# First version of a raw-Bass DLRM tower: one-hot and indirect-DMA embedding lookups, packed pairwise interactions and a three-layer MLP over five engines with hand-placed semaphores

A Trainium2 kernel in raw Bass, reviewed for correctness before it was run.

## The reference

~~~python
import numpy as np
import jax
import jax.numpy as jnp
def _softmax(x, axis=-1):
    return jax.nn.softmax(x, axis=axis)
def _gelu(x):
    return jax.nn.gelu(x, approximate=True)
def _silu(x):
    return jax.nn.silu(x)
def _sigmoid(x):
    return jax.nn.sigmoid(x)
def _layernorm(x, axis=-1, eps=1e-05):
    m = jnp.mean(x, axis=axis, keepdims=True)
    v = jnp.var(x, axis=axis, keepdims=True)
    return (x - m) / jnp.sqrt(v + eps)
def _scatter_add(tgt, idx, src, axis=0):
    return tgt.at[idx].add(src)
def _segment_sum(src, seg, n):
    return jax.ops.segment_sum(src, seg, n)
kernel_name = 'mk_dlrm_tower_d1_rec_r8_993cc0'
def setup_inputs(seed: int=0):
    np.random.seed(seed)
    _w = jnp.asarray
    def _rec_inputs():
        import jax
        import jax.numpy as jnp
        _tk = jax.random.key(seed)
        ids = jnp.stack([jax.random.randint(jax.random.fold_in(_tk, 200 + f), (512,), 0, v, jnp.int32) for f, v in enumerate([1000, 1250, 125000, 1250, 1250, 1000, 12500, 1250, 12500, 12500, 12500, 1000, 1250, 1250, 1250, 12500, 1000, 1000, 1250, 1000, 1000, 1000, 1250, 12500, 12500, 1000])], axis=1)
        tbl_0 = 0.05 * jax.random.normal(jax.random.fold_in(_tk, 500 + 0), (1000, 128), jnp.float32)
        tbl_1 = 0.05 * jax.random.normal(jax.random.fold_in(_tk, 500 + 1), (1250, 128), jnp.float32)
        tbl_2 = 0.05 * jax.random.normal(jax.random.fold_in(_tk, 500 + 2), (125000, 128), jnp.float32)
        tbl_3 = 0.05 * jax.random.normal(jax.random.fold_in(_tk, 500 + 3), (1250, 128), jnp.float32)
        tbl_4 = 0.05 * jax.random.normal(jax.random.fold_in(_tk, 500 + 4), (1250, 128), jnp.float32)
        tbl_5 = 0.05 * jax.random.normal(jax.random.fold_in(_tk, 500 + 5), (1000, 128), jnp.float32)
        tbl_6 = 0.05 * jax.random.normal(jax.random.fold_in(_tk, 500 + 6), (12500, 128), jnp.float32)
        tbl_7 = 0.05 * jax.random.normal(jax.random.fold_in(_tk, 500 + 7), (1250, 128), jnp.float32)
        tbl_8 = 0.05 * jax.random.normal(jax.random.fold_in(_tk, 500 + 8), (12500, 128), jnp.float32)
        tbl_9 = 0.05 * jax.random.normal(jax.random.fold_in(_tk, 500 + 9), (12500, 128), jnp.float32)
        tbl_10 = 0.05 * jax.random.normal(jax.random.fold_in(_tk, 500 + 10), (12500, 128), jnp.float32)
        tbl_11 = 0.05 * jax.random.normal(jax.random.fold_in(_tk, 500 + 11), (1000, 128), jnp.float32)
        tbl_12 = 0.05 * jax.random.normal(jax.random.fold_in(_tk, 500 + 12), (1250, 128), jnp.float32)
        tbl_13 = 0.05 * jax.random.normal(jax.random.fold_in(_tk, 500 + 13), (1250, 128), jnp.float32)
        tbl_14 = 0.05 * jax.random.normal(jax.random.fold_in(_tk, 500 + 14), (1250, 128), jnp.float32)
        tbl_15 = 0.05 * jax.random.normal(jax.random.fold_in(_tk, 500 + 15), (12500, 128), jnp.float32)
        tbl_16 = 0.05 * jax.random.normal(jax.random.fold_in(_tk, 500 + 16), (1000, 128), jnp.float32)
        tbl_17 = 0.05 * jax.random.normal(jax.random.fold_in(_tk, 500 + 17), (1000, 128), jnp.float32)
        tbl_18 = 0.05 * jax.random.normal(jax.random.fold_in(_tk, 500 + 18), (1250, 128), jnp.float32)
        tbl_19 = 0.05 * jax.random.normal(jax.random.fold_in(_tk, 500 + 19), (1000, 128), jnp.float32)
        tbl_20 = 0.05 * jax.random.normal(jax.random.fold_in(_tk, 500 + 20), (1000, 128), jnp.float32)
        tbl_21 = 0.05 * jax.random.normal(jax.random.fold_in(_tk, 500 + 21), (1000, 128), jnp.float32)
        tbl_22 = 0.05 * jax.random.normal(jax.random.fold_in(_tk, 500 + 22), (1250, 128), jnp.float32)
        tbl_23 = 0.05 * jax.random.normal(jax.random.fold_in(_tk, 500 + 23), (12500, 128), jnp.float32)
        tbl_24 = 0.05 * jax.random.normal(jax.random.fold_in(_tk, 500 + 24), (12500, 128), jnp.float32)
        tbl_25 = 0.05 * jax.random.normal(jax.random.fold_in(_tk, 500 + 25), (1000, 128), jnp.float32)
        _rk = jax.random.fold_in(_tk, 7)
        r_dense_features = -0.000520686 + 1.00062 * jax.random.normal(jax.random.fold_in(_rk, 101), (512, 128), jnp.float32)
        W_top1 = 0.0405887 * jax.random.normal(jax.random.fold_in(_tk, 801), (607, 512), jnp.float32)
        W_top2 = 0.0441942 * jax.random.normal(jax.random.fold_in(_tk, 802), (512, 256), jnp.float32)
        W_top3 = 0.0625 * jax.random.normal(jax.random.fold_in(_tk, 803), (256, 1), jnp.float32)
        b_top1 = jnp.zeros((512,), jnp.float32)
        b_top2 = jnp.zeros((256,), jnp.float32)
        return (r_dense_features, ids, tbl_0, tbl_1, tbl_2, tbl_3, tbl_4, tbl_5, tbl_6, tbl_7, tbl_8, tbl_9, tbl_10, tbl_11, tbl_12, tbl_13, tbl_14, tbl_15, tbl_16, tbl_17, tbl_18, tbl_19, tbl_20, tbl_21, tbl_22, tbl_23, tbl_24, tbl_25, W_top1, b_top1, W_top2, b_top2, W_top3)
    r_dense_features, ids, tbl_0, tbl_1, tbl_2, tbl_3, tbl_4, tbl_5, tbl_6, tbl_7, tbl_8, tbl_9, tbl_10, tbl_11, tbl_12, tbl_13, tbl_14, tbl_15, tbl_16, tbl_17, tbl_18, tbl_19, tbl_20, tbl_21, tbl_22, tbl_23, tbl_24, tbl_25, W_top1, b_top1, W_top2, b_top2, W_top3 = _rec_inputs()
    def _L0_rec_setup():
        import jax, jax.numpy as jnp
        import numpy as np
        F = 26
        N = F + 1
        _TRIU_I, _TRIU_J = np.triu_indices(N, k=1)
        key = jax.random.key(seed)
        k1, k2 = jax.random.split(key)
        B, D = (2048, 128)
        dense_features = jax.random.normal(k1, (B, D), dtype=jnp.float32)
        sparse_features = jax.random.normal(k2, (B, F, D), dtype=jnp.float32)
        return {'dense_features': dense_features, 'sparse_features': sparse_features}
    _L0_rec_all = _L0_rec_setup()
    _L0_rec_in = {k: v for k, v in _L0_rec_all.items() if k in ()}
    del _L0_rec_all
    return {'r_dense_features': r_dense_features, 'ids': ids, 'tbl_0': tbl_0, 'tbl_1': tbl_1, 'tbl_2': tbl_2, 'tbl_3': tbl_3, 'tbl_4': tbl_4, 'tbl_5': tbl_5, 'tbl_6': tbl_6, 'tbl_7': tbl_7, 'tbl_8': tbl_8, 'tbl_9': tbl_9, 'tbl_10': tbl_10, 'tbl_11': tbl_11, 'tbl_12': tbl_12, 'tbl_13': tbl_13, 'tbl_14': tbl_14, 'tbl_15': tbl_15, 'tbl_16': tbl_16, 'tbl_17': tbl_17, 'tbl_18': tbl_18, 'tbl_19': tbl_19, 'tbl_20': tbl_20, 'tbl_21': tbl_21, 'tbl_22': tbl_22, 'tbl_23': tbl_23, 'tbl_24': tbl_24, 'tbl_25': tbl_25, 'W_top1': W_top1, 'b_top1': b_top1, 'W_top2': W_top2, 'b_top2': b_top2, 'W_top3': W_top3}
def reference(r_dense_features, ids, tbl_0, tbl_1, tbl_2, tbl_3, tbl_4, tbl_5, tbl_6, tbl_7, tbl_8, tbl_9, tbl_10, tbl_11, tbl_12, tbl_13, tbl_14, tbl_15, tbl_16, tbl_17, tbl_18, tbl_19, tbl_20, tbl_21, tbl_22, tbl_23, tbl_24, tbl_25, W_top1, b_top1, W_top2, b_top2, W_top3):
    import jax
    import jax.numpy as jnp
    def _L0_rec_ref(dense_features, sparse_features):
        import jax, jax.numpy as jnp
        import numpy as np
        F = 26
        N = F + 1
        _TRIU_I, _TRIU_J = np.triu_indices(N, k=1)
        combined = jnp.concatenate([dense_features[:, None, :], sparse_features], axis=1)
        interactions = jnp.einsum('bnd,bmd->bnm', combined, combined)
        interactions_flat = interactions[:, _TRIU_I, _TRIU_J]
        return jnp.concatenate([dense_features, interactions_flat], axis=1)
    e = jnp.stack([tbl_0[ids[:, 0]], tbl_1[ids[:, 1]], tbl_2[ids[:, 2]], tbl_3[ids[:, 3]], tbl_4[ids[:, 4]], tbl_5[ids[:, 5]], tbl_6[ids[:, 6]], tbl_7[ids[:, 7]], tbl_8[ids[:, 8]], tbl_9[ids[:, 9]], tbl_10[ids[:, 10]], tbl_11[ids[:, 11]], tbl_12[ids[:, 12]], tbl_13[ids[:, 13]], tbl_14[ids[:, 14]], tbl_15[ids[:, 15]], tbl_16[ids[:, 16]], tbl_17[ids[:, 17]], tbl_18[ids[:, 18]], tbl_19[ids[:, 19]], tbl_20[ids[:, 20]], tbl_21[ids[:, 21]], tbl_22[ids[:, 22]], tbl_23[ids[:, 23]], tbl_24[ids[:, 24]], tbl_25[ids[:, 25]]], axis=1)
    z = _L0_rec_ref(r_dense_features, e)
    z = z.reshape(z.shape[0], -1)
    h = jnp.concatenate([z, r_dense_features], axis=1)
    h = jnp.maximum(h @ W_top1 + b_top1, 0.0)
    h = jnp.maximum(h @ W_top2 + b_top2, 0.0)
    y = h @ W_top3
    return y
_drawn_inputs = setup_inputs
def setup_inputs(seed=0):
    import zlib
    import numpy as np
    out = dict(_drawn_inputs(seed))
    spreads = {'b_top1': (0.0, 0.1), 'b_top2': (0.0, 0.1)}
    factors = {}
    for name, (base, spread) in spreads.items():
        noise = np.random.default_rng([zlib.crc32(name.encode()), seed]).standard_normal(out[name].shape)
        drawn = base * np.exp(spread * noise) if base else spread * noise
        out[name] = jnp.asarray(drawn.astype(out[name].dtype))
    for name, factor in factors.items():
        out[name] = (out[name] * factor).astype(out[name].dtype)
    return out
~~~

## The kernel

A first version; none has passed the check yet.

The kernel computes the whole recommendation tower for 512 samples in four tiles of 128. Six 1000-row tables are looked up on the tensor engine as one-hot matmuls over a three-way bf16 split, and the other twenty tables are gathered by indirect DMA and transposed into `xt`. Four samples share each Gram matmul. The diagonal blocks are copied out, transposed into upper-triangle order and fed with the dense features through the MLP. PSUM evacuation is divided between the vector and scalar engines, and the next tile's transposes fill the gaps.

~~~python
from contextlib import ExitStack
import concourse.bass as bass
from concourse import mybir
F32 = mybir.dt.float32
BF16 = mybir.dt.bfloat16
F16 = mybir.dt.float16
I32 = mybir.dt.int32
ALU = mybir.AluOpType
ACT = mybir.ActivationFunctionType
P = 128
LOOKUP = [0, 16, 17, 19, 20, 21]
BANK = 512
SLOTS = 32
PACK = P // SLOTS
FILL_GROUPS = 3
def gather_groups(n_tables):
    groups = []
    for f in range(n_tables):
        if f in LOOKUP:
            continue
        if groups and groups[-1][-1] == f - 1 and len(groups[-1]) < BANK // P:
            groups[-1].append(f)
        else:
            groups.append([f])
    return sorted(groups, key=lambda g: -len(g))
def build(nc, dense, ids, ids_by_table, tables, W1, b1, W2, b2, W3, out):
    B, D = dense.shape
    NF = len(tables)
    N = NF + 1
    TILES = B // P
    PACKS = P // PACK
    PAIRS = N * (N - 1) // 2
    NCH = 3
    CH = PAIRS // NCH
    H1, H2 = W1.shape[1], W2.shape[1]
    K1, K2 = H1 // P, H2 // P
    GROUPS = gather_groups(NF)
    NG = len(GROUPS)
    GATHERED = [f for g in GROUPS for f in g]
    COL = {f: i for i, f in enumerate(GATHERED)}
    NL = len(LOOKUP)
    ROWS = tables[LOOKUP[0]].shape[0]
    RCH = -(-ROWS // P)
    RP = ROWS // RCH
    RING = 3
    CBANK = BANK // P
    CB = -(-(N - 1) // CBANK)
    GB = PACKS // CBANK
    ZUSES = CB + 1
    NC = K1 + K2 + K2
    assert CH * NCH == PAIRS and RP * RCH == ROWS and ZUSES % 2 == 0 and PACKS == SLOTS
    pair_at = [c * N - c * (c + 1) // 2 for c in range(N)]
    with ExitStack() as ctx:
        def sb(name, shape, dt):
            return ctx.enter_context(nc.sbuf_tensor(name, shape, dt))
        def banks(name, n):
            return [ctx.enter_context(nc.psum_tensor(f"{name}{i}", [P, BANK], F32)) for i in range(n)]
        def sem(name):
            return ctx.enter_context(nc.semaphore(name))
        ident = sb("ident", [P, P], F32)
        idx = sb("idx", [P, TILES, NF], I32)
        emb = sb("emb", [P, 2, len(GATHERED), D], F32)
        dense_sb = sb("dense_sb", [P, TILES, D], F32)
        xt = sb("xt", [P, B, SLOTS], F32)
        dense_t = sb("dense_t", [P, B], F32)
        rowid_i = sb("rowid_i", [P, RCH], I32)
        rowid = sb("rowid", [P, RCH], F32)
        want_i = sb("want_i", [RP, NL, B], I32)
        want = sb("want", [RP, NL, B], F16)
        table = sb("table", [RP, NL, RCH * D], F32)
        part = [sb(f"part{k}", [RP, RING, RCH * D], BF16) for k in range(3)]
        hot = sb("hot", [RP, RING, RCH, B], BF16)
        gram = sb("gram", [P, N - 1, PACKS], F32)
        z = sb("z", [PACKS, PACK, PAIRS], F32)
        zt = sb("zt", [CH, NCH, P], F32)
        w1a = sb("w1a", [P, H1], F32)
        w1z = sb("w1z", [CH, NCH, H1], F32)
        w1d = sb("w1d", [P, H1], F32)
        w2 = sb("w2", [P, K1, H2], F32)
        small = sb("small", [NC, P], F32)
        cols = sb("cols", [P, NC], F32)
        h1 = sb("h1", [P, K1, P], F32)
        h2 = sb("h2", [P, K2, P], F32)
        y = sb("y", [1, B], F32)
        tr_ps = banks("tr_ps", 2)
        gram_ps = banks("gram_ps", 2)
        sp_ps = banks("sp_ps", 2)
        mm_ps = banks("mm_ps", 2)
        b1_col, b2_col, w3_col = cols[:, 0:K1], cols[:, K1:K1 + K2], cols[:, K1 + K2:NC]
        s_idx = sem("s_idx")
        s_want = sem("s_want")
        s_dense = sem("s_dense")
        s_small = sem("s_small")
        s_w1 = sem("s_w1")
        s_w2 = sem("s_w2")
        s_out = sem("s_out")
        s_table = [sem(f"s_table{o}") for o in range(NL)]
        s_emb = [[sem(f"s_emb{t}_{g}") for g in range(NG)] for t in range(TILES)]
        s_zero = sem("s_zero")
        s_ident = sem("s_ident")
        s_iota = sem("s_iota")
        s_pad = sem("s_pad")
        s_rowid = sem("s_rowid")
        s_cast = sem("s_cast")
        s_part0 = sem("s_part0")
        s_rest = sem("s_rest")
        s_part1 = sem("s_part1")
        s_part2 = sem("s_part2")
        s_look = sem("s_look")
        s_lcopy = sem("s_lcopy")
        s_tr = sem("s_tr")
        s_trv = sem("s_trv")
        s_tra = sem("s_tra")
        s_gram = sem("s_gram")
        s_gv = sem("s_gv")
        s_ga = sem("s_ga")
        s_sp = sem("s_sp")
        s_spv = sem("s_spv")
        s_spa = sem("s_spa")
        s_l1 = sem("s_l1")
        s_l2 = sem("s_l2")
        s_l3 = sem("s_l3")
        s_h1v = sem("s_h1v")
        s_h1a = sem("s_h1a")
        s_h2v = sem("s_h2v")
        s_h2a = sem("s_h2a")
        s_y = sem("s_y")
        FIRST = 2
        NLC = min(NL, NG)
        def tr_use(t, g):
            return FIRST + t * NG + g
        def group_to_xt(copy, t, g):
            n, f = len(GROUPS[g]), GROUPS[g][0] + 1
            return copy(xt[:, t * P:(t + 1) * P, f:f + n].rearrange("p s f -> p f s"),
                        tr_ps[tr_use(t, g) % 2][:, 0:n * P].rearrange("p (f s) -> p f s", f=n))
        def gram_to_sb(copy, t, q, j):
            quad = slice(j * SLOTS, (j + 1) * SLOTS)
            src = gram_ps[(t * GB + q) % 2][quad, :].rearrange("p (i n) -> p i n", i=CBANK)
            return copy(gram[quad, :, q * CBANK:(q + 1) * CBANK].rearrange("p c i -> p i c"),
                        src[:, :, j * (N - 1):(j + 1) * (N - 1)])
        def column_to_z(copy, t, c):
            u = t * ZUSES + c // CBANK
            src = sp_ps[u % 2][0:PACKS, (c % CBANK) * P:(c % CBANK + 1) * P].rearrange("p (j r) -> p j r", j=PACK)
            return copy(z[:, :, pair_at[c]:pair_at[c] + N - 1 - c], src[:, :, c + 1:N])
        block = ctx.enter_context(nc.Block())
        @block.sync
        def _(sp):
            sp.dma_start(idx[:], ids.rearrange("(t p) f -> p t f", p=P)).then_inc(s_idx, 16)
            full = RP // 16 * 16
            for o in range(NL):
                rows = tables[LOOKUP[o]].rearrange("(p c) d -> p (c d)", c=RCH)
                sp.dma_start(table[0:full, o, :], rows[0:full]).then_inc(s_table[o], 16)
                sp.dma_start(table[full:RP, o, :], rows[full:RP]).then_inc(s_table[o], 16)
                if o == 0:
                    sp.dma_start(dense_sb[:], dense.rearrange("(t p) d -> p t d", p=P)).then_inc(s_dense, 16)
                    sp.dma_start(small[0:K1, :], b1.rearrange("(k p) -> k p", p=P)).then_inc(s_small, 16)
                    sp.dma_start(small[K1:K1 + K2, :], b2.rearrange("(k p) -> k p", p=P)).then_inc(s_small, 16)
                    sp.dma_start(small[K1 + K2:NC, :],
                                 W3.rearrange("(k p) o -> k (p o)", p=P)).then_inc(s_small, 16)
            sp.dma_start(w1a[:], W1[0:D, :]).then_inc(s_w1, 16)
            sp.dma_start(w1d[:], W1[D + PAIRS:2 * D + PAIRS, :]).then_inc(s_w1, 16)
            sp.dma_start(w1z[:], W1[D:D + PAIRS, :].rearrange("(k p) n -> p k n", p=CH)).then_inc(s_w1, 16)
            sp.dma_start(w2[:], W2.rearrange("(k p) n -> p k n", p=P)).then_inc(s_w2, 16)
            sp.wait_ge(s_y, TILES)
            sp.dma_start(out.rearrange("b o -> o b"), y[:]).then_inc(s_out, 16)
            sp.wait_ge(s_out, 16)
        @block.gpsimd
        def _(pool):
            nc.gpsimd.memset(ident[:], 0.0).then_inc(s_zero, 1)
            nc.gpsimd.iota(rowid_i[:], pattern=[[1, RCH]], base=0, channel_multiplier=RCH).then_inc(s_iota, 1)
            pool.wait_ge(s_zero, 1)
            nc.gpsimd.affine_select(out=ident[:], in_=ident[:], compare_op=ALU.not_equal, fill=1.0, base=0,
                                    pattern=[[-1, P]], channel_multiplier=1).then_inc(s_ident, 1)
            pool.wait_ge(s_idx, 16)
            for t in range(TILES):
                for g, group in enumerate(GROUPS):
                    if t >= 2:
                        pool.wait_ge(s_tr, tr_use(t - 2, g) + 1)
                    for f in group:
                        nc.gpsimd.indirect_dma_start(
                            out=emb[:, t % 2, COL[f], :], out_offset=None, in_=tables[f],
                            in_offset=bass.IndirectOffsetOnAxis(ap=idx[:, t, f:f + 1], axis=0),
                        ).then_inc(s_emb[t][g], 16)
        @block.tensor
        def _(pe):
            def inputs():
                pe.wait_ge(s_ident, 1)
                pe.wait_ge(s_dense, 16)
                for t in range(TILES):
                    last = nc.tensor.transpose(tr_ps[0][:, t * P:(t + 1) * P], dense_sb[:, t, :], ident[:])
                last.then_inc(s_tr, 1)
                pe.wait_ge(s_small, 48)
                nc.tensor.transpose(tr_ps[1][:, 0:NC], small[:], ident[0:NC, 0:NC]).then_inc(s_tr, 1)
            def lookup(o):
                pe.wait_ge(s_part2, o + 1)
                pe.wait_ge(s_part1, o + 1)
                if o >= 2:
                    pe.wait_ge(s_lcopy, o - 1)
                for c in range(RCH):
                    for k in range(3):
                        last = nc.tensor.matmul(mm_ps[o % 2][:, 0:B], part[k][:, o % RING, c * D:(c + 1) * D],
                                                hot[:, o % RING, c, :], start=(c == 0 and k == 0),
                                                stop=(c == RCH - 1 and k == 2))
                last.then_inc(s_look, 1)
            def group(t, g):
                u = tr_use(t, g)
                pe.wait_ge(s_emb[t][g], 16 * len(GROUPS[g]))
                pe.wait_ge(s_tra if u % 2 else s_trv, u // 2)
                for i, f in enumerate(GROUPS[g]):
                    last = nc.tensor.transpose(tr_ps[u % 2][:, i * P:(i + 1) * P], emb[:, t % 2, COL[f], :],
                                               ident[:])
                last.then_inc(s_tr, 1)
            def gram_bank(t, q):
                u = t * GB + q
                if u >= 2:
                    pe.wait_ge(s_gv, u - 1)
                    pe.wait_ge(s_ga, u - 1)
                for i in range(CBANK):
                    s = t * P + (q * CBANK + i) * PACK
                    last = nc.tensor.matmul(
                        gram_ps[u % 2][:, i * P:i * P + PACK * (N - 1)].rearrange("p (s n) -> p s n", s=PACK),
                        xt[:, s:s + PACK, :].rearrange("p s n -> p (s n)"), xt[:, s:s + PACK, 0:N - 1],
                        start=True, stop=True)
                last.then_inc(s_gram, 1)
            def gram_tile(t):
                u = tr_use(t, NG - 1)
                pe.wait_ge(s_trv, u // 2 + 1 if u % 2 == 0 else (u - 1) // 2 + 1)
                pe.wait_ge(s_tra, (u + 1) // 2)
                pe.wait_ge(s_lcopy, NL)
                pe.wait_ge(s_pad, 1)
                for q in range(GB):
                    gram_bank(t, q)
            def spread(t):
                pe.wait_ge(s_gv, GB * (t + 1))
                pe.wait_ge(s_ga, GB * (t + 1))
                for b in range(CB):
                    u = t * ZUSES + b
                    pe.wait_ge(s_spa if u % 2 else s_spv, u // 2)
                    for c in range(b * CBANK, min(N - 1, (b + 1) * CBANK)):
                        last = nc.tensor.transpose(sp_ps[u % 2][0:PACKS, (c % CBANK) * P:(c % CBANK + 1) * P],
                                                   gram[:, c, :], ident[:])
                    last.then_inc(s_sp, 1)
            def pairs(t):
                u = t * ZUSES + CB
                pe.wait_ge(s_spv, (u + 1) // 2)
                pe.wait_ge(s_spa, u // 2)
                for k in range(NCH):
                    for j in range(PACK):
                        at = k * P + j * PACKS
                        last = nc.tensor.transpose(sp_ps[u % 2][0:CH, at:at + PACKS],
                                                   z[:, j, k * CH:(k + 1) * CH], ident[0:PACKS, 0:PACKS])
                last.then_inc(s_sp, 1)
            def layer1_dense(t):
                if t == 0:
                    pe.wait_ge(s_w1, 48)
                    pe.wait_ge(s_lcopy, NL)
                else:
                    pe.wait_ge(s_h1v, t)
                    pe.wait_ge(s_h1a, t)
                for m in range(K1):
                    for w in (w1a, w1d):
                        nc.tensor.matmul(mm_ps[0][:, m * P:(m + 1) * P], w[:, m * P:(m + 1) * P],
                                         dense_t[:, t * P:(t + 1) * P], start=(m == 0 and w is w1a),
                                         stop=False, skip_group_check=True)
            def layer1_pairs(t):
                pe.wait_ge(s_spa, (t + 1) * ZUSES // 2)
                for m in range(K1):
                    for k in range(NCH):
                        last = nc.tensor.matmul(mm_ps[0][:, m * P:(m + 1) * P], w1z[:, k, m * P:(m + 1) * P],
                                                zt[:, k, :], start=False, stop=(k == NCH - 1),
                                                skip_group_check=True)
                last.then_inc(s_l1, 1)
            def layer2(t):
                if t == 0:
                    pe.wait_ge(s_w2, 16)
                else:
                    pe.wait_ge(s_y, t)
                pe.wait_ge(s_h1v, t + 1)
                pe.wait_ge(s_h1a, t + 1)
                for m in range(K2):
                    for k in range(K1):
                        last = nc.tensor.matmul(mm_ps[1][:, m * P:(m + 1) * P], w2[:, k, m * P:(m + 1) * P],
                                                h1[:, k, :], start=(k == 0), stop=(k == K1 - 1))
                last.then_inc(s_l2, 1)
            def layer3(t):
                pe.wait_ge(s_h2v, t + 1)
                pe.wait_ge(s_h2a, t + 1)
                for k in range(K2):
                    last = nc.tensor.matmul(mm_ps[1][0:1, K2 * P:(K2 + 1) * P], w3_col[:, k:k + 1],
                                            h2[:, k, :], start=(k == 0), stop=(k == K2 - 1))
                last.then_inc(s_l3, 1)
            inputs()
            for o in range(NL):
                lookup(o)
                if o < NG:
                    group(0, o)
            for g in range(NL, NG):
                group(0, g)
            for t in range(TILES):
                more = list(range(FILL_GROUPS)) if t + 1 < TILES else []
                gram_tile(t)
                layer1_dense(t)
                spread(t)
                if more:
                    group(t + 1, more.pop(0))
                pairs(t)
                if more:
                    group(t + 1, more.pop(0))
                layer1_pairs(t)
                if more:
                    group(t + 1, more.pop(0))
                layer2(t)
                layer3(t)
                if t + 1 < TILES:
                    for g in range(FILL_GROUPS, NG):
                        group(t + 1, g)
        @block.vector
        def _(dve):
            def rows():
                dve.wait_ge(s_iota, 1)
                nc.vector.tensor_copy(rowid[:], rowid_i[:]).then_inc(s_rowid, 1)
                dve.wait_ge(s_rowid, 1)
            def build(o):
                dve.wait_ge(s_part0, o + 1)
                if o >= RING:
                    dve.wait_ge(s_look, o - RING + 1)
                tab = table[:, o, :]
                nc.vector.tensor_tensor(tab, tab, part[0][:, o % RING, :], ALU.subtract).then_inc(s_rest, 1)
                dve.wait_ge(s_cast, o + 1)
                for c in range(RCH):
                    nc.vector.tensor_scalar(hot[:, o % RING, c, :], want[:, o, :], rowid[0:RP, c:c + 1], None,
                                            ALU.is_equal)
                dve.wait_ge(s_part1, o + 1)
                nc.vector.tensor_tensor(part[2][:, o % RING, :], tab, part[1][:, o % RING, :],
                                        ALU.subtract).then_inc(s_part2, 1)
            def dense_copy():
                dve.wait_ge(s_tr, 1)
                nc.vector.tensor_copy(xt[:, :, 0], tr_ps[0][:, 0:B])
                nc.vector.tensor_copy(dense_t[:], tr_ps[0][:, 0:B]).then_inc(s_trv, 1)
            def group_copy(t, g):
                u = tr_use(t, g)
                if u % 2 == 0:
                    dve.wait_ge(s_tr, u + 1)
                    group_to_xt(nc.vector.tensor_copy, t, g).then_inc(s_trv, 1)
            def gram_copy(t):
                for q in range(GB):
                    dve.wait_ge(s_gram, t * GB + q + 1)
                    for j in range(PACK // 2):
                        last = gram_to_sb(nc.vector.tensor_copy, t, q, j)
                    last.then_inc(s_gv, 1)
            def spread_copy(t):
                for b in range(0, CB, 2):
                    dve.wait_ge(s_sp, t * ZUSES + b + 1)
                    for c in range(b * CBANK, min(N - 1, (b + 1) * CBANK)):
                        last = column_to_z(nc.vector.tensor_copy, t, c)
                    last.then_inc(s_spv, 1)
            def relu(out_, in_, bias):
                return nc.vector.tensor_scalar(out_, in_, bias, 0.0, ALU.add, ALU.max)
            def layer1_relu(t):
                if t == 0:
                    dve.wait_ge(s_tra, 1)
                dve.wait_ge(s_l1, t + 1)
                for m in range(K1 // 2):
                    last = relu(h1[:, m, :], mm_ps[0][:, m * P:(m + 1) * P], b1_col[:, m:m + 1])
                last.then_inc(s_h1v, 1)
            def layer2_relu(t):
                dve.wait_ge(s_l2, t + 1)
                for m in range(K2 // 2):
                    last = relu(h2[:, m, :], mm_ps[1][:, m * P:(m + 1) * P], b2_col[:, m:m + 1])
                last.then_inc(s_h2v, 1)
            nc.vector.memset(xt[:, :, N:SLOTS], 0.0).then_inc(s_pad, 1)
            rows()
            build(0)
            dense_copy()
            for o in range(NL):
                if o + 1 < NL:
                    build(o + 1)
                if o < NG:
                    group_copy(0, o)
            for g in range(NL, NG):
                group_copy(0, g)
            for t in range(TILES):
                more = list(range(FILL_GROUPS)) if t + 1 < TILES else []
                gram_copy(t)
                spread_copy(t)
                if more:
                    group_copy(t + 1, more.pop(0))
                if more:
                    group_copy(t + 1, more.pop(0))
                layer1_relu(t)
                if more:
                    group_copy(t + 1, more.pop(0))
                layer2_relu(t)
                if t + 1 < TILES:
                    for g in range(FILL_GROUPS, NG):
                        group_copy(t + 1, g)
        @block.scalar
        def _(act):
            def cast(o):
                if o == 0:
                    act.wait_ge(s_want, 16)
                nc.scalar.copy(want[:, o, :], want_i[:, o, :]).then_inc(s_cast, 1)
            def build(o):
                act.wait_ge(s_table[o], 32)
                if o >= RING:
                    act.wait_ge(s_look, o - RING + 1)
                nc.scalar.copy(part[0][:, o % RING, :], table[:, o, :]).then_inc(s_part0, 1)
                cast(o)
                act.wait_ge(s_rest, o + 1)
                nc.scalar.copy(part[1][:, o % RING, :], table[:, o, :]).then_inc(s_part1, 1)
            def lookup_copy(o):
                act.wait_ge(s_look, o + 1)
                nc.scalar.copy(xt[:, :, LOOKUP[o] + 1], mm_ps[o % 2][:, 0:B]).then_inc(s_lcopy, 1)
            def group_copy(t, g):
                u = tr_use(t, g)
                if u % 2 == 1:
                    act.wait_ge(s_tr, u + 1)
                    group_to_xt(nc.scalar.copy, t, g).then_inc(s_tra, 1)
            def gram_copy(t):
                for q in range(GB):
                    act.wait_ge(s_gram, t * GB + q + 1)
                    for j in range(PACK // 2, PACK):
                        last = gram_to_sb(nc.scalar.copy, t, q, j)
                    last.then_inc(s_ga, 1)
            def spread_copy(t):
                for b in range(1, CB, 2):
                    act.wait_ge(s_sp, t * ZUSES + b + 1)
                    for c in range(b * CBANK, min(N - 1, (b + 1) * CBANK)):
                        last = column_to_z(nc.scalar.copy, t, c)
                    last.then_inc(s_spa, 1)
            def pairs_copy(t):
                u = t * ZUSES + CB
                act.wait_ge(s_sp, u + 1)
                nc.scalar.copy(zt[:].rearrange("p k (q j) -> p k j q", j=PACK),
                               sp_ps[u % 2][0:CH, 0:NCH * P].rearrange("p (k j q) -> p k j q", k=NCH, j=PACK)
                               ).then_inc(s_spa, 1)
            def relu(out_, in_, bias):
                return nc.scalar.activation(out_, in_, ACT.Relu, bias=bias)
            def layer1_relu(t):
                act.wait_ge(s_l1, t + 1)
                for m in range(K1 // 2, K1):
                    last = relu(h1[:, m, :], mm_ps[0][:, m * P:(m + 1) * P], b1_col[:, m:m + 1])
                last.then_inc(s_h1a, 1)
            def layer2_relu(t):
                act.wait_ge(s_l2, t + 1)
                for m in range(K2 // 2, K2):
                    last = relu(h2[:, m, :], mm_ps[1][:, m * P:(m + 1) * P], b2_col[:, m:m + 1])
                last.then_inc(s_h2a, 1)
            def result(t):
                act.wait_ge(s_l3, t + 1)
                nc.scalar.copy(y[0:1, t * P:(t + 1) * P], mm_ps[1][0:1, K2 * P:(K2 + 1) * P]).then_inc(s_y, 1)
            for o in range(NL):
                act.dma_start(want_i[:, o, :], ids_by_table[LOOKUP[o]].partition_broadcast(RP)
                              ).then_inc(s_want, 16)
            act.wait_ge(s_want, 16 * NL)
            build(0)
            act.wait_ge(s_tr, 2)
            nc.scalar.copy(cols[:], tr_ps[1][:, 0:NC]).then_inc(s_tra, 1)
            act.wait_ge(s_tra, 1)
            for o in range(NL):
                if o + 1 < NL:
                    build(o + 1)
                lookup_copy(o)
                if o < NG:
                    group_copy(0, o)
            for g in range(NL, NG):
                group_copy(0, g)
            for t in range(TILES):
                more = list(range(FILL_GROUPS)) if t + 1 < TILES else []
                gram_copy(t)
                spread_copy(t)
                if more:
                    group_copy(t + 1, more.pop(0))
                pairs_copy(t)
                if more:
                    group_copy(t + 1, more.pop(0))
                layer1_relu(t)
                if more:
                    group_copy(t + 1, more.pop(0))
                layer2_relu(t)
                result(t)
                if t + 1 < TILES:
                    for g in range(FILL_GROUPS, NG):
                        group_copy(t + 1, g)
N_TABLES = 26
def kernel(**inputs):
    import numpy as np
    import concourse.bacc as bacc
    from concourse.bass_utils import run_bass_kernel_spmd
    nc = bacc.Bacc("TRN2", target_bir_lowering=False, num_devices=1)
    names = ["r_dense_features", "ids"] + [f"tbl_{f}" for f in range(N_TABLES)]
    names += ["W_top1", "b_top1", "W_top2", "b_top2", "W_top3"]
    arrays = {name: np.ascontiguousarray(inputs[name]) for name in names}
    arrays["ids_by_table"] = np.ascontiguousarray(arrays["ids"].T)
    aps = {name: nc.dram_tensor(f"in_{name}", a.shape, mybir.dt.from_np(a.dtype), kind="ExternalInput").ap()
           for name, a in arrays.items()}
    out = nc.dram_tensor("out", (arrays["ids"].shape[0], 1), F32, kind="ExternalOutput").ap()
    build(nc, aps["r_dense_features"], aps["ids"], aps["ids_by_table"],
          [aps[f"tbl_{f}"] for f in range(N_TABLES)],
          aps["W_top1"], aps["b_top1"], aps["W_top2"], aps["b_top2"], aps["W_top3"], out)
    r = run_bass_kernel_spmd(nc, [{f"in_{name}": a for name, a in arrays.items()}], core_ids=[0])
    return r.results[0]["out"]
~~~

## The check

The check is the build for the chip, then a run in the instruction-level simulator with its race detector on. The run must end, and the outputs must be finite and agree with the reference within bounds. The ways it can end:

A. it passes
B. a data race: two accesses to the same memory (SBUF, PSUM or DRAM) that nothing orders, a PSUM bank conflict among them
C. a semaphore race: a wait that different increments can meet, or an increment or clear that is not ordered with a wait and can change what the wait sees
D. deadlock or hang: instructions wait on each other for ever, whether the build finds the cycle, the simulator stops, or the run times out
E. NaN or inf turns up in an output or on the way
F. wrong values: finite, but they differ from the reference by more than the check allows
G. a read of memory that was never written or still holds another tile's data, or an access out of bounds
H. the build refuses the kernel: no space, an operand or instruction that the hardware rules do not allow, or a check of the builder such as low-precision accumulation
I. the chip stops the program with an error

## The review, before the run

Numbers used: B=512, N=27, TILES=4, PAIRS=351=3·117, RP·RCH=125·8=1000, NG=6, GB=8, CB=7, ZUSES=8.

**Space.** The SBUF tensors sum to about 207,600 bytes per partition, against roughly 212,992 usable. It is tight but fits. PSUM is exactly eight banks, and there are about 66 semaphores.

**Lookup path.**
- ACT writes `part[0]`, and DVE waits on `s_part0` before subtracting in place. ACT waits on `s_rest` before `part[1]`, and DVE waits on `s_part1` before `part[2]`. This also orders DVE's own reread of `tab`.
- Ring slots are reused only after `s_look >= o-2`, on both ACT and DVE.
- `mm_ps[o % 2]` reuse waits on `s_lcopy >= o-1`.
- Ids up to 999 are exact in fp16. `rowid = 8p+c` matches the "(p c) d" table layout.

**Transpose banks.** Use u leaves `s_tr` at u+1. Even uses drain on DVE and odd uses on ACT, and PE waits for `u // 2`. For the last group of tile 0, u=7, so the Gram stage needs `s_trv>=4` and `s_tra>=4`, which is four uses of each parity. `emb` is overwritten only after `tr_use(t - 2, g) + 1`.

**Gram.** Bank u waits for both copiers at u-1. DVE reads partitions 0–63 and ACT reads 64–127 of one bank, so the quadrants differ. Columns 104–127 of each block are never written and never read. Pad slots 27–31 are zeroed and guarded by `s_pad`.

**Spread and pairs.** Each tile adds four to `s_spv` (b=0,2,4,6) and four to `s_spa` (b=1,3,5 plus the pair copy). This matches `u // 2`, `(u + 1) // 2` and `(t + 1) * ZUSES // 2`. `pair_at` gives 0, 26, 51, the triu order. Sample `q*4+j` agrees between `gram`, `z` and `zt`. Reuse of `gram`, `z` and `zt` in the next tile is ordered through PE program order.

**MLP accumulation.** In layer 1 one `start` clears the bank's bits. The other column blocks overwrite first and then add, so the single start is right. Layer 2 groups close before the next start. W1 rows split as 0:128, 128:479 and 479:607, matching the concatenation. `h1`, `h2` and `y` are guarded by `s_l1`, `s_l2` and `s_y`.

**Semaphores.** Compute semaphores have one producer each. Shared DMA semaphores are waited at their full sums (32, 48, 96, 16·len). The later `act.wait_ge(s_want, 16)` is redundant because the wait for 96 precedes it.

**Deadlock.** Following PE, DVE and ACT through o=0..5 and one tile iteration shows no wait that needs a later instruction of the waiter. Pool's waits name transposes from two tiles earlier.

**Least trusted place: the ReLU evacuations.** DVE's `layer1_relu` executes `dve.wait_ge(s_l1, t + 1)` and reads `mm_ps[0]` columns 0–255. ACT's version executes `act.wait_ge(s_l1, t + 1)` and reads columns 256–511 of the same bank, on all 128 partitions.

One PE increment releases both, and nothing orders one against the other. `layer2_relu` repeats this on `mm_ps[1]`, with DVE on columns 0–127 and ACT on 128–255, both released by `s_l2`.

The bytes are disjoint, but the bank and quadrants are the same. The Trainium skill, "PSUM — Partial Sum Buffer", states that two engines on one bank and quadrant collide even when both only read and the columns are disjoint. It adds that colliding reads mostly return wrong data.

Everywhere else the kernel avoids this: `tr_ps` and `sp_ps` have one reading engine per bank, and `gram_ps` is split by quadrant. Here no line closes the suspicion. Whether the check sees it depends on whether the race detector counts read against read. If it does not, the rest looks clean. Giving each engine its own bank, or making one wait for the other, would remove it.

**Other residual risk.** Little SBUF is left for builder constants, and operand rules such as the int32-to-fp16 ACT copy could be refused.

Chances: A 41, B 44, C 3, D 2, E 1, F 2, G 2, H 4, I 1.

Forecast: B

## The result

The version failed with a data race.

~~~text
PsumBankConflict: PSUM bank conflict (core 0): Activation READ(mm_ps0) and the earlier DVE READ(mm_ps0) both use PSUM bank 6, partitions 0-31, and nothing orders them: the earlier instruction is DVE instruction #100 and engine Activation is only synchronized with DVE instructions through #97. Two engines may not access one 2048-byte PSUM bank within the same 32-partition quadrant at the same time, reads included and whether or not their bytes overlap (here partitions 0-127 on DVE and 0-127 on Activation): the bank is one single-ported RAM per partition and the hardware does not arbitrate. On trn2 the NEFF runs to completion and NRT reports TRAINIUM_NC_ERROR_TYPE_PSUM_COLLISION (NRT_EXEC_COMPLETED_WITH_ERR, code 1004), a colliding read can return corrupted data and a colliding Activation or DVE write is mostly dropped; measured for every pairing of a PE write, an Activation read or write and a DVE read or write in one block, clean across quadrants and across banks. Order the two with a semaphore wait, or put them on different banks. (neuron-cc's scheduler fences such pairs, in a pass concourse does not run; Tile serializes the accesses to each PSUM bank.)
Prior Instruction I-1330 : DVE TensorScalarPtr out=[dt.float32@h1_set+128:[[512, 128], [1, 128]]] in=[dt.float32@mm_ps0_set+128:[[512, 128], [1, 128]], dt.float32@cols_set+1:[[8, 128], [1, 1]], 0] op0=AluOpType.add reverse0=False op1=AluOpType.max reverse1=False apply_transpose=False is_tensor_scalar_addr=False is_scalar_tensor_tensor=False is_tensor_tensor_scan=False negate_second_output=False  update:S[s_h1v]++1
Current Instruction I-1598 : ACT Activation wait:S[s_l1]>=1 out=[dt.float32@h1_set+256:[[512, 128], [1, 128]]] in=[dt.float32@mm_ps0_set+256:[[512, 128], [1, 128]], dt.float32@cols_set+2:[[8, 128], [1, 1]], 1, 0] func=ActivationFunctionType.Relu 
~~~

## The repair

A later version passed the same check. Against the failing version:

~~~diff
--- before.py
+++ after.py
@@ -48,7 +48,7 @@
     GB = PACKS // CBANK
     ZUSES = CB + 1
     NC = K1 + K2 + K2
-    assert CH * NCH == PAIRS and RP * RCH == ROWS and ZUSES % 2 == 0 and PACKS == SLOTS
+    assert CH * NCH == PAIRS and RP * RCH == ROWS and ZUSES % 2 == 0 and PACKS == SLOTS and K2 == 2
     pair_at = [c * N - c * (c + 1) // 2 for c in range(N)]
     with ExitStack() as ctx:
         def sb(name, shape, dt):
@@ -129,6 +129,11 @@
         NLC = min(NL, NG)
         def tr_use(t, g):
             return FIRST + t * NG + g
+        def layer1_ps(m):
+            return mm_ps[m // (K1 // 2)][:, m % (K1 // 2) * P:(m % (K1 // 2) + 1) * P]
+        def layer2_ps(m):
+            return mm_ps[m][:, 0:P]
+        layer3_ps = mm_ps[1][0:1, P:2 * P]
         def group_to_xt(copy, t, g):
             n, f = len(GROUPS[g]), GROUPS[g][0] + 1
             return copy(xt[:, t * P:(t + 1) * P, f:f + n].rearrange("p s f -> p f s"),
@@ -255,38 +260,36 @@
                     pe.wait_ge(s_w1, 48)
                     pe.wait_ge(s_lcopy, NL)
                 else:
-                    pe.wait_ge(s_h1v, t)
-                    pe.wait_ge(s_h1a, t)
+                    pe.wait_ge(s_y, t)
                 for m in range(K1):
                     for w in (w1a, w1d):
-                        nc.tensor.matmul(mm_ps[0][:, m * P:(m + 1) * P], w[:, m * P:(m + 1) * P],
-                                         dense_t[:, t * P:(t + 1) * P], start=(m == 0 and w is w1a),
+                        nc.tensor.matmul(layer1_ps(m), w[:, m * P:(m + 1) * P],
+                                         dense_t[:, t * P:(t + 1) * P],
+                                         start=(m % (K1 // 2) == 0 and w is w1a),
                                          stop=False, skip_group_check=True)
             def layer1_pairs(t):
                 pe.wait_ge(s_spa, (t + 1) * ZUSES // 2)
                 for m in range(K1):
                     for k in range(NCH):
-                        last = nc.tensor.matmul(mm_ps[0][:, m * P:(m + 1) * P], w1z[:, k, m * P:(m + 1) * P],
+                        last = nc.tensor.matmul(layer1_ps(m), w1z[:, k, m * P:(m + 1) * P],
                                                 zt[:, k, :], start=False, stop=(k == NCH - 1),
                                                 skip_group_check=True)
                 last.then_inc(s_l1, 1)
             def layer2(t):
                 if t == 0:
                     pe.wait_ge(s_w2, 16)
-                else:
-                    pe.wait_ge(s_y, t)
                 pe.wait_ge(s_h1v, t + 1)
                 pe.wait_ge(s_h1a, t + 1)
                 for m in range(K2):
                     for k in range(K1):
-                        last = nc.tensor.matmul(mm_ps[1][:, m * P:(m + 1) * P], w2[:, k, m * P:(m + 1) * P],
+                        last = nc.tensor.matmul(layer2_ps(m), w2[:, k, m * P:(m + 1) * P],
                                                 h1[:, k, :], start=(k == 0), stop=(k == K1 - 1))
                 last.then_inc(s_l2, 1)
             def layer3(t):
                 pe.wait_ge(s_h2v, t + 1)
                 pe.wait_ge(s_h2a, t + 1)
                 for k in range(K2):
-                    last = nc.tensor.matmul(mm_ps[1][0:1, K2 * P:(K2 + 1) * P], w3_col[:, k:k + 1],
+                    last = nc.tensor.matmul(layer3_ps, w3_col[:, k:k + 1],
                                             h2[:, k, :], start=(k == 0), stop=(k == K2 - 1))
                 last.then_inc(s_l3, 1)
             inputs()
@@ -361,12 +364,12 @@
                     dve.wait_ge(s_tra, 1)
                 dve.wait_ge(s_l1, t + 1)
                 for m in range(K1 // 2):
-                    last = relu(h1[:, m, :], mm_ps[0][:, m * P:(m + 1) * P], b1_col[:, m:m + 1])
+                    last = relu(h1[:, m, :], layer1_ps(m), b1_col[:, m:m + 1])
                 last.then_inc(s_h1v, 1)
             def layer2_relu(t):
                 dve.wait_ge(s_l2, t + 1)
                 for m in range(K2 // 2):
-                    last = relu(h2[:, m, :], mm_ps[1][:, m * P:(m + 1) * P], b2_col[:, m:m + 1])
+                    last = relu(h2[:, m, :], layer2_ps(m), b2_col[:, m:m + 1])
                 last.then_inc(s_h2v, 1)
             nc.vector.memset(xt[:, :, N:SLOTS], 0.0).then_inc(s_pad, 1)
             rows()
@@ -439,16 +442,16 @@
             def layer1_relu(t):
                 act.wait_ge(s_l1, t + 1)
                 for m in range(K1 // 2, K1):
-                    last = relu(h1[:, m, :], mm_ps[0][:, m * P:(m + 1) * P], b1_col[:, m:m + 1])
+                    last = relu(h1[:, m, :], layer1_ps(m), b1_col[:, m:m + 1])
                 last.then_inc(s_h1a, 1)
             def layer2_relu(t):
                 act.wait_ge(s_l2, t + 1)
                 for m in range(K2 // 2, K2):
-                    last = relu(h2[:, m, :], mm_ps[1][:, m * P:(m + 1) * P], b2_col[:, m:m + 1])
+                    last = relu(h2[:, m, :], layer2_ps(m), b2_col[:, m:m + 1])
                 last.then_inc(s_h2a, 1)
             def result(t):
                 act.wait_ge(s_l3, t + 1)
-                nc.scalar.copy(y[0:1, t * P:(t + 1) * P], mm_ps[1][0:1, K2 * P:(K2 + 1) * P]).then_inc(s_y, 1)
+                nc.scalar.copy(y[0:1, t * P:(t + 1) * P], layer3_ps).then_inc(s_y, 1)
             for o in range(NL):
                 act.dma_start(want_i[:, o, :], ids_by_table[LOOKUP[o]].partition_broadcast(RP)
                               ).then_inc(s_want, 16)
~~~

## Which parts matter

Each of these was run through the same check:

- only the part of the repair at lines 51 to 132 (from `assert CH * NCH == PAIRS and RP * RCH == ROWS and ZUSES % 2 == 0 and P`) of the failing version: failed with a data race, as before
- the repair without its part at lines 258 to 269 (from `pe.wait_ge(s_h1v, t)`) of the failing version: gave wrong values ("output 0 (512, 1): relative error 8.569e-01 (under 2e-2 is asked for); farthest at (472, 0): 0.3776198625564575 for -0.3471307158470154")
- the repair without its part at lines 276 to 282 (from `else:`) of the failing version: gave wrong values ("output 0 (512, 1): relative error 1.726e+00 (under 2e-2 is asked for); farthest at (110, 0): 1.395961880683899 for 0.10920003056526184")
- the repair without its part at lines 289 to 364 (from `last = nc.tensor.matmul(mm_ps[1][0:1, K2 * P:(K2 + 1) * P], w3_col[:, `) of the failing version: gave wrong values ("output 0 (512, 1): relative error 2.906e+00 (under 2e-2 is asked for); farthest at (337, 0): -2.03924560546875 for 0.6984461545944214")
- the repair without its part at lines 369 to 442 (from `last = relu(h2[:, m, :], mm_ps[1][:, m * P:(m + 1) * P], b2_col[:, m:m`) of the failing version: failed with a data race, as before
- the repair without its part at lines 447 to 451 (from `last = relu(h2[:, m, :], mm_ps[1][:, m * P:(m + 1) * P], b2_col[:, m:m`) of the failing version: gave wrong values ("output 0 (512, 1): relative error 1.011e+00 (under 2e-2 is asked for); farthest at (337, 0): -0.08270605653524399 for 0.6984461545944214")

## Why

**The fault.** Layer 1 puts all four 128-column output blocks in one PSUM bank, `mm_ps[0]`, and two engines drain it. DVE's `layer1_relu` loops over `range(K1 // 2)` and reads columns 0–255. ACT's loops over `range(K1 // 2, K1)` and reads columns 256–511.

Both wait on `s_l1 >= t + 1`; DVE's extra `dve.wait_ge(s_tra, 1)` at t=0 covers ACT's early copy into `cols`, not this read. A single PE increment, `last.then_inc(s_l1, 1)`, therefore releases both, and neither read waits for the other. Each read covers all 128 partitions, so they share every quadrant of the bank, and disjoint columns do not separate them.

**The numbers in the message.** The banks are allocated in the order `tr_ps` 0–1, `gram_ps` 2–3, `sp_ps` 4–5, `mm_ps` 6–7, so `mm_ps0` is bank 6. The ACT wait is `S[s_l1]>=1`, so this is t=0. Counting DVE instructions from 1:

- The pad memset and the `rowid` copy are 2.
- Six `build` calls of 10 reach 62.
- `dense_copy` reaches 64, and the even uses of tile 0's groups (g=0, 2, 4) reach 67.
- `gram_copy(0)` adds 8·2 and reaches 83.
- `spread_copy(0)` adds 4+4+4+2 and reaches 97.
- `group_copy(1, 0)` is 98, and the two ReLUs are 99 and 100.

The last spread copy, #97, is ordered before ACT: `pairs(0)` waits on `s_spv >= 4`, and PE's later `s_l1` carries that to ACT. Nothing carries #98–#100 to ACT before its ReLU read. The pair reported is DVE m=1 (offset 128) against ACT m=2 (offset 256).

`layer2_relu` has the same shape on `mm_ps[1]`, released by `s_l2`. The failing run stopped earlier, so no run isolates that second conflict.

**What the repair does.** `layer1_ps(m)` puts m=0,1 in `mm_ps[0]` and m=2,3 in `mm_ps[1]`. `layer2_ps(m)` gives each half its own bank. After that DVE reads only `mm_ps[0]`, and ACT reads only `mm_ps[1]` in these stages. The conflict is cured, because the two reads no longer touch the same RAM.

**What the runs decide.**

- The helpers and the `K2 == 2` assert alone still race, since nothing uses the helpers.
- Without the part at 369–442, which holds DVE's layer-2 read and ACT's layer-1 read, the race remains. By the code the layer 1 reads on `mm_ps[0]` and the layer 2 reads on `mm_ps[1]` would then both conflict; which one was raised is not printed.
- The other four omissions give wrong values because producers and readers no longer agree on addresses. With 258–269 left out, for example, layer 1's dense and pair products all go to `mm_ps[0]` while ACT reads `mm_ps[1]`. With 447–451 left out, ACT reads m=1 at columns 128–255, though layer 2 wrote it at 0–127.

These changes must therefore move together.

**Lines that support the move.**

- `start=(m % (K1 // 2) == 0 and w is w1a)` gives each of the two banks its own clear.
- `pe.wait_ge(s_y, t)` moves to `layer1_dense` because layer 1 now overwrites `mm_ps[1]`, where `result(t-1)` reads. By code order it also covers layer 2's old wait.

Neither was run apart from the address change beside it.

**Lines outside the fault.** The assert only guards the shape. In DVE's `layer1_relu` the new expression gives the same addresses as the old one. Layer 3's old columns 256–383 of `mm_ps[1]` are free under the new layout, so keeping them in both writer and reader looks possible; not run.

## On a chip

Yes, it would do harm where the two reads overlap in time, which is likely since one increment releases both. The Trainium skill page on PSUM reports measured collisions for a ScalarE read against a VectorE read on one bank and quadrant, even at disjoint columns: error 1004, and mostly wrong data for the colliding readers. That this kernel's short reads overlap on every run is not shown.

## The review in hindsight

The review was right in both letter and place. The deciding step was to compare each pair of evacuating engines by bank and quadrant instead of by bytes: "One PE increment releases both, and nothing orders one against the other", followed by "The bytes are disjoint, but the bank and quadrants are the same."

Checking the other shared banks first made the two ReLU stages stand out. `tr_ps` and `sp_ps` have one reading engine per bank, and `gram_ps` is split at partition 64.

The remaining doubt, whether the detector counts read against read, could not be closed from the code. It explains the near-even chances for A and B. The message settles it with "reads included".

The first of the two remedies the review names, a bank per engine, is the one the repair took. Its reading of `layer2_relu` as a second instance fits the code, though no run isolates it. No real flaw stands out.

## What to carry to other kernels

When two engines share the draining of one PSUM result, compare them by 2 KiB bank and 32-partition quadrant, reads included; disjoint columns do not separate them. One semaphore increment that releases both engines does not by itself order them with each other, so check that each has its own bank or its own quadrants, or that a wait orders the two accesses. When outputs move to another bank, move every writer and reader together, give each bank its own accumulation start, and recheck which earlier reader the next write must wait for.
